# A change to a kernel

A Trainium2 kernel in raw Bass. Each change is traced through the code before it is run; then its result is given, and at the end why.

## The inputs

From the reference program:

~~~python
kernel_name = 'mk_gnn_resnorm_d2_gnn_r8_3687d6'
~~~

The reference program's inputs, by name, type and shape:

~~~text
x: float32 [12500, 64]
src: int32 [200000]
dst: int32 [200000]
edge_attr_64: float32 [200000, 64]
edge_weight: float32 [200000]
L1_gnn_WQ: float32 [64, 64]
L1_gnn_bQ: float32 [64]
L1_gnn_WK: float32 [64, 64]
L1_gnn_bK: float32 [64]
L1_gnn_WE: float32 [64, 64]
L1_gnn_bE: float32 [64]
L1_gnn_WV: float32 [64, 64]
L1_gnn_bV: float32 [64]
~~~

## The kernel

This version passes the check below. Parts that the changes do not touch are left out, as marked.

~~~python
import math
from contextlib import ExitStack
import concourse.bass as bass
from concourse import mybir
F32 = mybir.dt.float32
BF16 = mybir.dt.bfloat16
I32 = mybir.dt.int32
U32 = mybir.dt.uint32
ALU = mybir.AluOpType
ACT = mybir.ActivationFunctionType
AX = mybir.AxisListType.X
P = 128
STEPS = 10
# ... lines 14 to 16 left out
GT = 4
GE = GT * P
CG = 4
CT = CG * GT
CE = CG * GE
NB = 10
ROUND = 12582912.0
TILES = 1568
PAIRS = TILES // 2
RUN = 8
DENSE_TILES = 1088
# ... lines 28 to 31 left out
GROUP = 1024
TPI = 6
# ... lines 34 to 40 stand in the diff
CHUNKS = [(19, 0), (16, 2), (36, 1), (36, 1), (36, 1), (36, 1), (33, 1), (15, 1), (14, 1), (13, 1), (11, 1), (7, 1)]
SUM_CHUNKS = 2
# ... lines 43 to 47 left out
LN_BLOCKS = 14
KVQ_BLOCKS = 7
EDGE_BUFS = 6
KV_BUFS = 4
# ... lines 52 to 63 left out
def general(nc, ctx, sem, x, src, dst, edge_attr, edge_weight, WQ, bQ, WK, bK, WE, bE, WV, bV, out):
    N, D = x.shape
    E = src.shape[0]
    DH = D // HEADS
    NJ = -(-N // P // (2 * NB)) * 2 * NB
# ... lines 69 to 71 left out
    NT = P * NJ
# ... lines 73 to 76 left out
    NQ = EP // GE
    QB = -(-NQ // P)
    NT_TILES = NQ * GT
    WRAP = 2 * CG
    NODE_PAIRS = NJ // (2 * NB)
    NODE_BLOCKS = 2 * NODE_PAIRS
# ... lines 83 to 87 left out
    node_rows = nc.dram_tensor("any_node_rows", [NT, D], F32).ap()
    edge_rows = nc.dram_tensor("edge_rows", [EP + P, D], F32).ap()
# ... lines 90 to 105 left out
    src_idx = sb("src_idx", [P, (NQ + WRAP) * GT], I32)
# ... lines 107 to 109 left out
    rows_in = sb("rows_in", [P, 2, CT, D])
# ... lines 111 to 133 left out
    first = sb("first", [P, 1])
# ... lines 135 to 190 left out
    class EdgeSems:
        def __init__(self, name, parts):
            def one(what):
                return sem(f"{what}_{name}")
            def pair(what):
                return [sem(f"{what}_{name}{b}") for b in range(2)]
# ... lines 197 to 213 left out
    S_ATT = EdgeSems("att", 1)
# ... lines 215 to 249 left out
    def run_sp(sp):
# ... lines 251 to 266 left out
        for b, to in ((bK, w_kvq[D:D + 1, 0:D]), (bV, w_kvq[D:D + 1, D:2 * D]), (bQ, w_kvq[D:D + 1, 2 * D:3 * D]), (bE, w_e[D:D + 1, :])):
            sp.dma_start(to, b.rearrange("(p f) -> p f", p=1)).then_inc(loaded_w, 16)
# ... lines 269 to 275 left out
        def zero_ends(S, F):
            rows, half = edge_rows, P // 2
            end = rows.shape[0] - P
            for b in range(2):
                sp.dma_start(rows[end + b * half:end + (b + 1) * half, :], zeros[0:half, 0:D]).then_inc(S.rows_stored[b], 16)
        def load_same(S, b, at):
            rows = P if S is S_ATT else D
            sp.dma_start(same[0:rows, b, :], same_rows[at].partition_broadcast(rows)).then_inc(S.same_ready[b], 16)
# ... lines 284 to 298 left out
        def store_steps(S, F, parts):
# ... lines 300 to 303 left out
            sp.dma_start(node_rows_v, u_sb[:, :]).then_inc(S.node_stored, 16)
            for k0, n_steps in parts:
                with sp.Fori(0, n_steps) as kk:
# ... lines 307 to 310 left out
                    with sp.Fori(0, NODE_PAIRS) as j:
                        for b in range(2):
# ... lines 313 to 315 left out
                            sp.dma_start(node_rows_v[:, cols], u_sb[:, cols]).then_inc(S.node_stored, 16)
            for b in range(2):
                sp.wait_ge(S.same_ready[b], 16 * (1 + STEPS * n_pairs))
        store_steps(S_ALL, 0, ALL_PARTS)
        with sp.Fori(0, NODE_PAIRS) as j:
            for b in range(2):
                n = j * 2 + b
                sp.wait_ge(kvq_copied, n + 1)
                sp.dma_start(kv_rows_v[:, bass.ds(n * NB, NB), :], kvq_out[:, b, :, 0:2 * D]).then_inc(kvq_stored[b], 16)
# ... lines 325 to 331 left out
        def load_attr(b, at):
            for grp in range(CG):
                for a, of in enumerate((attr_rows_v, q_starts_v)):
                    sp.dma_start(attr_in[:, b, grp * GT:(grp + 1) * GT, a * D:(a + 1) * D],
                                 of[:, at(grp), :, :].rearrange("p g u f -> p (g u) f")).then_inc(attr_loaded[b], 16)
# ... lines 337 to 353 left out
    def run_pool(pool):
# ... lines 355 to 367 left out
        def gather_ends(S, k, F):
            for b in range(2):
                wait_count(pool, S.rows_stored[b], (k + 1) * (16 * (PAIRS - F)) + 16)
            with pool.Fori(0, NODE_PAIRS) as j:
                for b in range(2):
# ... lines 373 to 375 left out
                    for t in range(NB):
                        g.indirect_dma_start(out=ends_in[:, b, t, :], out_offset=None, in_=edge_rows,
                                             in_offset=bass.IndirectOffsetOnAxis(ap=end_st[:, b, t:t + 1].bitcast(U32), axis=0)).then_inc(S.ends_gathered[b], 16)
        def gather_steps(S, F, parts):
            n_pairs = PAIRS - F
            for part, (k0, n_steps) in enumerate(parts):
                with pool.Fori(0, n_steps) as kk:
                    k = kk + k0
                    wait_count(pool, S.node_stored, k * (16 * NODE_BLOCKS) + 16)
                    with pool.Fori(0, n_pairs) as i:
                        for b in range(2):
# ... lines 387 to 389 left out
                            for t in range(CT):
                                g.indirect_dma_start(out=rows_in[:, b, t, :], out_offset=None, in_=node_rows,
                                                     in_offset=bass.IndirectOffsetOnAxis(ap=src_st[:, b, t:t + 1].bitcast(U32), axis=0)).then_inc(S.gathered[part][b], 16)
# ... lines 393 to 403 left out
        with pool.Fori(0, PAIRS) as i:
            for b in range(2):
# ... lines 406 to 408 left out
                for t in range(CT):
                    g.indirect_dma_start(out=kv_in[:, b, t, :], out_offset=None, in_=kv_rows,
                                         in_offset=bass.IndirectOffsetOnAxis(ap=src_st[:, b, t:t + 1].bitcast(U32), axis=0)).then_inc(S_ATT.gathered[0][b], 16)
# ... lines 412 to 415 left out
        half = E // 32 * 16
# ... lines 417 to 495 left out
    def run_dve(dve):
# ... lines 497 to 512 left out
        for a, to in ((0, src_pf), (1, dst_pf), (2, w_p[:, 0:NT_TILES])):
# ... lines 514 to 686 left out
        def att_messages(i, first, last):
            for n in range(PG):
# ... lines 689 to 692 left out
                if g == 0:
                    dve.wait_ge(S_ATT.gathered[0][b], (i + 1) * (16 * CT))
# ... lines 695 to 721 left out
        with dve.Fori(0, NODE_PAIRS) as j:
            for b in range(2):
# ... lines 724 to 726 left out
                v.tensor_copy(end_st[:, b, :], end_idx[:, bass.ds((j * 2 + b + 2) * NB, NB)]).then_inc(S_ATT.end_staged, 1)
# ... lines 728 to 730 left out
    def run_pe(pe):
        for S in (S_ALL, S_ATT):
# ... lines 733 to 742 left out
        for nat in (src_f, dst_f, w_nat):
            for r in range(QB):
                rows = min(P, NQ - r * P)
# ... lines 746 to 772 left out
        def turn_steps(S, F, parts):
            n_pairs = PAIRS - F
            for k0, n_steps in parts:
                with pe.Fori(0, n_steps) as kk:
                    k = kk + k0
                    def pair(i):
# ... lines 779 to 849 left out
        at = (s + RUN / 2) * 2 * P / E
        slope = round(2 * N * at * 2 * P / E)
        first = round(N * at * at - P / 2 - slope * (RUN - 1) / 2)
# ... lines 853 to 862 left out
    at = lo
# ... lines 864 to 867 left out
def fast(nc, ctx, sem, run_sem, flag, flag_ready, x, src, dst, edge_attr, edge_weight, WQ, bQ, WK, bK, WE, bE, WV, bV, out):
    N, D = x.shape
    E = src.shape[0]
    DH = D // HEADS
    assert D == 64 and DH * HEADS == D
    NB = -(-N // P)
    NT = NB * P
    LAST = N - (NB - 1) * P
    NQ = TILES // 4
# ... lines 877 to 881 left out
    RUNS = window_starts(E, N, NT - P)
    BASE = [first + slope * r for _, n, first, slope in RUNS for r in range(n)]
# ... lines 884 to 887 left out
    ITERS = (TILES - DENSE_TILES) // TPI
# ... lines 889 to 891 left out
    SPILL_ROWS = SPILL * P
    GROUP_NODES = [HALF if g else NT for g in range(GROUPS)]
    GROUP_ROW = [TRASH_ROWS + sum(GROUP_NODES[:g]) + g * SPILL_ROWS for g in range(GROUPS)]
    DENSE_ROWS = GROUP_ROW[-1] + GROUP_NODES[-1] + SPILL_ROWS
# ... lines 896 to 900 left out
    GROUP_BLOCKS = [range(8 * g, min(8 * g + 8, DENSE_BLOCKS)) for g in range(GROUPS)]
# ... lines 902 to 905 left out
    node_rows = [nc.dram_tensor(f"node_rows{h}", [NT, D], F32).ap() for h in range(2)]
# ... lines 907 to 909 left out
    dense = nc.dram_tensor("dense", [DENSE_ROWS * GROUP, 1], F32).ap()
# ... lines 911 to 915 left out
    src_idx = sb("src_idx", [P, TILES], I32)
    w_tab = sb("w_tab", [P, TILES])
    rel = sb("rel", [P, TILES])
# ... lines 919 to 922 left out
    earlier = prior[:, P:2 * P]
    blank = sb("blank", [P, GROUP])
# ... lines 925 to 939 left out
    banks = ctx.enter_context(nc.psum_tensor("banks", [P, 8, 512], F32))
# ... lines 941 to 953 left out
    carve = Carver()
# ... lines 955 to 998 left out
    assert STREAMS * ROW + SPILL * 8 * P <= NB * D
    row_at = [(u_sb, 0), (arena, 0)], [(x_sb, 0), (arena, STREAMS * ROW)]
    row_in = [[z[:, at:at + STREAMS * ROW].rearrange("p (s e) -> p s e", s=STREAMS) for z, at in kinds] for kinds in row_at]
    nat_i = u_sb[:, 0:3 * QB * GE].rearrange("p (a r i) -> p a r i", a=3, i=GE)
    src_nat, dst_nat, w_nat = nat_i[:, 0].bitcast(I32), nat_i[:, 1].bitcast(I32), nat_i[:, 2]
# ... lines 1004 to 1009 stand in the diff
    rows_in = carve(ROWS, TPI, D)
    hot = carve(2, TPI, P)
    planes = carve(PLANES, 2, GROUP)
    spill_in = carve(2, SPILL, D)
    dense_sum = carve(3, 512)
# ... lines 1015 to 1020 stand in the diff
    kv_in = carve(KV_BUFS, 8, 2 * D)
    attr_in = carve(EDGE_BUFS, 8, D)
    q_in = carve(EDGE_BUFS, 4, D)
    dst_in = carve(EDGE_BUFS, 8 * P, dt=I32)
    dst_end = carve(8 * P, dt=I32)
# ... lines 1026 to 1035 left out
    carve.at = edges_end
# ... lines 1037 to 1040 left out
    bad_counted, bad_summed, pre, blank_set = sem("bad_counted"), sem("bad_summed"), sem("pre"), sem("blank_set")
# ... lines 1042 to 1050 left out
    spill_ready = sem("spill_ready")
    spill_written = sem("spill_written")
# ... lines 1053 to 1059 stand in the diff
    checks_made = sem("checks_made")
    key_stored = sem("key_stored")
# ... lines 1062 to 1077 left out
    node_first = sem("node_first")
    deg_vec = sem("deg_vec")
# ... lines 1080 to 1085 stand in the diff
    window_added = run_sem("window_added")
    window_read = run_sem("window_read")
    turned = run_sem("turned")
# ... lines 1089 to 1092 left out
    step_vec = run_sem("step_vec")
# ... lines 1094 to 1118 left out
    att_cleared = run_sem("att_cleared")
    steps_done = run_sem("steps_done")
# ... lines 1121 to 1134 stand in the diff
            upto = win[i + 1][0] if i + 1 < len(win) else NT
            while b < NB and (b + 1) * P <= upto:
                done[i].append(b)
                b += 1
# ... lines 1139 to 1145 stand in the diff
    DUE_UPTO = [0] * LOOPS
    for i, blocks in enumerate(DONE):
        at = i + 2 if i < ITERS - 3 else ITERS - 1 if i < ITERS - 1 else ITERS
        DUE[at] += blocks
        DUE_UPTO[at] = i + 1
    assert all(len(z) <= 4 for z in DUE)
# ... lines 1152 to 1166 left out
    merged, done_work = [], 0
    for z in FOLDED:
        merged.append(((done_work + work(z) / 2) / FOLDED_WORK, z))
        done_work += work(z)
    for r, z in enumerate(GROUP_ITEMS[0]):
        merged.append(((r + 0.5) / len(GROUP_ITEMS[0]) * RAW_SPAN, z))
    ITEMS = [z for at, z in sorted(merged)]
# ... lines 1174 to 1198 stand in the diff
        return k * PAIRS_PER + PAIRS_TO[m]
    def sum_slot(k, g):
# ... lines 1201 to 1208 left out
    def item_rows(item):
        kind, g, j = item
        at = GROUP_ROW[g] + (GROUP_NODES[g] if kind == "spill" else 0) + j * P
        return dense_v[at:at + P, :]
    UPDATES = []
    for i in range(LOOPS):
        late = [b for b in DUE[i] if b >= DENSE_BLOCKS]
        if late:
# ... lines 1217 to 1228 stand in the diff
    FOLD_ROUNDS = sum(n for n, near in CHUNKS[SUM_CHUNKS:])
    CHUNK_AT = [STREAMS * sum(n for n, near in CHUNKS[:c]) for c in range(len(CHUNKS))]
    assert len(ROUND_OF) == ROUNDS and all(n >= FAR + 2 for n, near in CHUNKS if not near)
    LOADS = [(c, i, min(LOAD_ROUNDS[CHUNKS[c][1]], CHUNKS[c][0] - i)) for c in CHUNK_ORDER for i in range(0, CHUNKS[c][0], LOAD_ROUNDS[CHUNKS[c][1]])]
    assert all(near == 1 for n, near in CHUNKS[SUM_CHUNKS:]) and STREAMS * FOLD_ROUNDS == FOLD_TILES
# ... lines 1234 to 1252 left out
    def clear(sp, g, c0, c1):
        at, rows = GROUP_ROW[g], GROUP_NODES[g] + SPILL_ROWS
        return sp.dma_start(dense_v[at:at + rows, c0:c1].rearrange("(j p) c -> p j c", p=P), blank[:, c0:c1].unsqueeze(1).broadcast_to([P, rows // P, c1 - c0]))
    def setup_sp(sp):
# ... lines 1257 to 1263 left out
        sp.dma_start(dense_v[0:1, :], blank[0:1, :]).then_inc(first_cleared, 16)
        clear(sp, GROUPS - 1, GROUP // 2, GROUP).then_inc(dense_cleared[GROUPS - 1][1], 16)
        sp.wait_ge(rows_loaded[0], 16)
        clear(sp, GROUPS - 1, 0, GROUP // 2).then_inc(dense_cleared[GROUPS - 1][0], 16)
        for g in range(GROUPS - 2, 0, -1):
            clear(sp, g, GROUP // 2, GROUP).then_inc(dense_cleared[g][1], 16)
            clear(sp, g, 0, GROUP // 2).then_inc(dense_cleared[g][0], 16)
        clear(sp, 0, 0, GROUP).then_inc(dense_cleared[0][0], 16)
        for to, of in ((w_kvq[0:D, 0:D], WK), (w_kvq[0:D, D:2 * D], WV), (w_kvq[0:D, 2 * D:3 * D], WQ)):
            sp.dma_start(to, of).then_inc(tables, 16)
        for to, of in ((w_kvq[D:D + 1, 0:D], bK), (w_kvq[D:D + 1, D:2 * D], bV), (w_kvq[D:D + 1, 2 * D:3 * D], bQ)):
            sp.dma_start(to, of.rearrange("(p f) -> p f", p=1)).then_inc(tables, 16)
# ... lines 1276 to 1284 left out
    def run_sp(sp):
        for k in range(STEPS):
            for m in range(LOADS_PER):
                n = k * LOADS_PER + m
                if n >= SLOTS:
                    k0, m0 = divmod(n - SLOTS, LOADS_PER)
# ... lines 1291 to 1298 stand in the diff
        for n in range(NB // KVQ_BLOCKS):
            sp.wait_ge(kvq_copied, n + 1)
# ... lines 1301 to 1323 left out
        for c in range(NB // LN_BLOCKS):
            sp.wait_ge(y_made, c + 1)
            j0, j1 = c * LN_BLOCKS, (c + 1) * LN_BLOCKS
            whole = min(j1, NB - 1)
            sp.dma_start(out[j0 * P:whole * P, :].rearrange("(j p) f -> p j f", p=P), u_sb[:, j0 * D:whole * D].rearrange("p (j f) -> p j f", f=D)).then_inc(y_stored, 16)
# ... lines 1329 to 1333 left out
    def setup_pool(pool):
# ... lines 1335 to 1349 left out
        for at, n, first, slope in RUNS:
# ... lines 1351 to 1356 left out
        gp = nc.gpsimd
        for r in range(ROUNDS):
# ... lines 1359 to 1371 left out
            if r == ROUNDS - FETCH_AT:
                pool.wait_ge(spill_named, 1)
                for of, to in ((src, spill_src), (dst, spill_dst), (edge_weight, spill_w)):
                    for b in range(SPILL):
                        gp.indirect_dma_start(out=to[:, b:b + 1], out_offset=None, in_=of.rearrange("(e o) -> e o", o=1),
                                             in_offset=bass.IndirectOffsetOnAxis(ap=spill_edge[:, b:b + 1].bitcast(U32), axis=0)).then_inc(spill_fetched, 16)
            pool.wait_ge(adds_ready, ADDS_READY[r])
            for s, t in enumerate(round_tiles(r)):
                if i and not folded:
                    pool.wait_ge(added[s], 16 * r)
                if not CHUNKS[c][1]:
                    gp.indirect_dma_start(out=dense, out_offset=bass.IndirectOffsetOnAxis(ap=add_idx[:, t:t + 1].bitcast(U32), axis=0),
                                         in_=add_w[:, t:t + 1], in_offset=None, compute_op=ALU.add).then_inc(added[s], 16)
                else:
                    idx = add_idx if folded else dense_idx
                    gp.indirect_dma_start(out=dense, out_offset=bass.IndirectOffsetOnAxis(ap=idx[:, t:t + 1].bitcast(U32), axis=0),
                                         in_=add_w[:, t:t + 1], in_offset=None).then_inc(added[s], 16)
        pool.wait_ge(spill_ready, 1)
        for b in range(SPILL):
            gp.indirect_dma_start(out=dense, out_offset=bass.IndirectOffsetOnAxis(ap=spill_idx[:, b:b + 1].bitcast(U32), axis=0),
                                 in_=spill_w[:, b:b + 1], in_offset=None).then_inc(spill_written, 16)
    def run_pool(pool):
# ... lines 1394 to 1405 stand in the diff
                        gp.indirect_dma_start(out=spill_in[:, k % 2, b, :], out_offset=None, in_=node_rows[k % 2],
# ... lines 1407 to 1414 stand in the diff
        last.then_inc(att_tables, 1)
        for b in range(2):
            pool.wait_ge(kvq_stored[b], 16 * (NB // KVQ_BLOCKS))
        for a in range(ATT):
            if a >= KV_BUFS:
                pool.wait_ge(msg_made, a + 1 - KV_BUFS)
            for s in range(8):
                t = a * 8 + s
                gp.indirect_dma_start(out=kv_in[:, a % KV_BUFS, s, :], out_offset=None, in_=kv_rows,
                                     in_offset=bass.IndirectOffsetOnAxis(ap=src_idx[:, t:t + 1].bitcast(U32), axis=0)).then_inc(kv_gathered[a % KV_BUFS], 16)
    def setup_act(act):
# ... lines 1426 to 1429 left out
        def load_rows(n):
# ... lines 1431 to 1433 left out
            for a, of in enumerate((key_rows,) if c >= SUM_CHUNKS else (key_rows, edge_weight)):
                rows = of[at:at + size * STREAMS * P].rearrange("(s e) -> s e", s=STREAMS)[:, 0:(m + 2 * near) * P]
                act.dma_start(row_in[n % 2][a][:, :, 0:(m + 2 * near) * P], rows.partition_broadcast(P)).then_inc(rows_loaded[n % 2], 16)
# ... lines 1437 to 1439 left out
        for rnd in range(ROUNDS):
# ... lines 1441 to 1446 left out
            while n < hots_upto(rnd):
# ... lines 1448 to 1450 left out
                for t in range(HB):
                    col = n * HB + t
                    last = nc.scalar.activation(hot_hw[:, n % 2, t, :], hot_hi[:, n % 2, t, :], ACT.Copy, scale=w_tab[:, col:col + 1])
                last.then_inc(hots_scaled, 1)
                n += 1
        act.wait_ge(roots_in, 1)
        nc.scalar.activation(root[:, :, :], deg[:, :, :], ACT.Sqrt).then_inc(roots_out, 1)
# ... lines 1458 to 1465 stand in the diff
                act.wait_ge(unit_loaded[n % SLOTS], 16 * (n // SLOTS + 1))
# ... lines 1467 to 1474 stand in the diff
                act.wait_ge(sum_turned, sums_before(k, g))
            at = sum_slot(k, g)
            nc.scalar.activation(dense_sum[:, at, :], banks[:, at, :], ACT.Copy).then_inc(sum_copied, 1)
        def store(k, n):
            kind, i, what = UPDATES[n]
# ... lines 1480 to 1493 stand in the diff
        for c in range(NB // LN_BLOCKS):
            act.wait_ge(ln_in, c + 1)
# ... lines 1496 to 1540 left out
        at = P + 8 * BASE_TURNS + a % 2 * 8 * HEADS
        return banks[:, 7, at:at + 8 * HEADS].rearrange("p (t h) -> p t h", h=HEADS)
    def by_node(z, j0, j1):
        return z[:, j0 * D:j1 * D].rearrange("p (j f) -> p j f", f=D)
    def spread(z, n):
        return z.unsqueeze(2).broadcast_to([P, n, D])
    def setup_dve(dve):
# ... lines 1548 to 1552 left out
        v.memset(blank[:, :], 0.0).then_inc(blank_set, 1)
# ... lines 1554 to 1556 left out
        def copy_turned(n, to):
            to_v = to.rearrange("p (q u) -> p u q", u=4)
            for r in range(QB):
                rows = min(P, NQ - r * P)
                m = n * QB + r
                dve.wait_ge(nat_turned, m + 1)
                v.tensor_copy(to_v[:, :, r * P:r * P + rows], banks[:, m % 4, :].rearrange("p (u q) -> p u q", u=4)[:, :, 0:rows]).then_inc(nat_copied, 1)
# ... lines 1564 to 1597 left out
        half, edge = E // P, E % P
# ... lines 1599 to 1645 left out
        iota_ps = banks[:, 7, 0:P]
# ... lines 1647 to 1691 left out
        for rnd in range(ROUNDS):
# ... lines 1693 to 1698 left out
            if not near:
# ... lines 1700 to 1709 left out
                idx = add_idx[:, cols].rearrange("p (s i) -> p s i", s=STREAMS)[:, :, i]
# ... lines 1711 to 1785 left out
        fin(v.tensor_tensor(root[:, :, :], root[:, :, :], fix[:, :, :], ALU.mult))
        v.tensor_tensor(inv_in9[:, :], inv_in9[:, :], root[:, 1, :], ALU.mult)
# ... lines 1788 to 1794 stand in the diff
        v.tensor_scalar(spill_idx, spill_dst, GROUP.bit_length() - 1, None, ALU.logical_shift_right)
        v.tensor_scalar(spill_low, spill_dst, GROUP - 1, None, ALU.bitwise_and)
        late(v.tensor_tensor(spill_w, spill_w, spill_list[:, :, 2], ALU.mult))
        late(v.tensor_copy(spill_row[:, :, 1], spill_idx))
        late(v.scalar_tensor_tensor(spill_row[:, :, 1], spill_row[:, :, 1], float(HALF + SPILL_ROWS), spill_base, ALU.mult, ALU.add))
        late(v.tensor_scalar(spill_row[:, :, 1], spill_row[:, :, 1], float(DENSE_ROWS - 1), None, ALU.min))
# ... lines 1801 to 1811 left out
        dve.wait_ge(node_first, 16)
        v.tensor_scalar(flag[:, :], bad_all[:, 3:4], 0.0, None, ALU.is_gt).then_inc(flag_ready, 1)
# ... lines 1814 to 1825 stand in the diff
            win = banks[:, 5 + (k * LOOPS + i) % 2, :]
            first, size = WIN[i]
            old = WIN[i - 1][0] + WIN[i - 1][1] if i else first
# ... lines 1829 to 1834 left out
            for o, at, m in pieces(first, old, AGG):
                last = v.tensor_tensor(agg[:, at:at + m], win[:, o:o + m], agg[:, at:at + m], ALU.add)
            for o, at, m in pieces(old, first + size, AGG):
# ... lines 1838 to 1853 stand in the diff
            i3, o3 = spread(inv_in9[:, j0:j0 + m], m), spread(out_scale[:, j0:j0 + m], m)
            step(v.tensor_tensor(part, part, u3, ALU.add))
            step(v.tensor_tensor(part, part, i3, ALU.mult))
# ... lines 1857 to 1863 stand in the diff
            for i in range(LOOPS):
# ... lines 1865 to 1872 stand in the diff
                    parts = banks[:, 3 + (k * LOOPS + i) % 2, 0:256].rearrange("p (j f) -> p j f", f=D)
                    late = [b for b in done if b < DENSE_BLOCKS]
                    if late:
                        step(v.tensor_copy(carry[:, late[0] - FIRST_BLOCK:late[-1] + 1 - FIRST_BLOCK, :], parts[:, 0:len(late), :]))
                    if len(late) < len(done):
                        last = update(k, parts[:, len(late):len(done), :], done[len(late)], len(done) - len(late))
                        last.then_inc(updated, 1)
                        dve.wait_ge(updated, k * len(UPDATES) + UPDATED_AT[done[-1]] + 1)
                if i < ITERS:
# ... lines 1882 to 1889 stand in the diff
                    j0, m = GROUP_BLOCKS[g][0], len(GROUP_BLOCKS[g])
                    part = banks[:, sum_slot(k, g), 0:m * D].rearrange("p (j f) -> p j f", f=D)
                    if g == GROUPS - 1:
                        step(v.tensor_tensor(part[:, FIRST_BLOCK - j0:m, :], part[:, FIRST_BLOCK - j0:m, :], carry[:, :, :], ALU.add))
                    last = update(k, part, j0, m)
# ... lines 1895 to 1901 stand in the diff
            m = LN_BLOCKS
            norm(v.tensor_reduce(stat[:, 0, :], s3, AX, ALU.add))
# ... lines 1904 to 1915 left out
        for c in range(NB // LN_BLOCKS):
            j0, j1 = c * LN_BLOCKS, (c + 1) * LN_BLOCKS
# ... lines 1918 to 1927 left out
        def picks(a):
# ... lines 1929 to 1939 left out
            v.tensor_tensor(pick[:, a % 2, :].rearrange("p (r e) -> p r e", r=4), att_buf(a).rearrange("p (r e) -> p r e", r=4), base_ps.unsqueeze(2).broadcast_to([P, 4, 2 * P]), ALU.is_equal).then_inc(pick_made, 1)
            v.tensor_tensor(put[:, a % PUT_BUFS, :, :], iota_ps.unsqueeze(1).broadcast_to([P, 8, P]), rel[:, t].unsqueeze(2).broadcast_to([P, 8, P]), ALU.is_equal).then_inc(pick_made, 1)
# ... lines 1942 to 1951 left out
        def add_messages(a):
            win = banks[:, 5 + a % 2, :]
# ... lines 1954 to 1963 left out
        def finish(a):
# ... lines 1965 to 1967 left out
            if done:
                if a >= ATT:
                    dve.wait_ge(att_scattered, a + 1)
                j0, m = done[0], len(done)
# ... lines 1972 to 1995 left out
    def setup_pe(pe):
# ... lines 1997 to 1999 left out
        for nat in (dst_nf, src_nf, w_nat):
            if nat is w_nat:
                pe.wait_ge(w_loaded, 16 * 3)
            for r in range(QB):
                rows = min(P, NQ - r * P)
# ... lines 2005 to 2010 left out
        mm = nc.tensor.matmul
# ... lines 2012 to 2015 left out
        for n in range(HOT_BATCHES):
            if n == hots_upto(COUNTED_AT):
                pe.wait_ge(bad_counted, 1)
                mm(banks[0:1, 6, 0:1], bad[:, 6:7], ones[:, 0:1], start=True, stop=True, skip_group_check=True).then_inc(bad_summed, 1)
            if n == hots_upto(FOLD_ROUNDS - 1):
                pe.wait_ge(spill_counted, 1)
                mm(banks[:, 6, 0:1], earlier, spill_count[:, 0:1], start=True, stop=True, skip_group_check=True)
                mm(banks[0:1, 6, 8:10], ones[:, 0:1], spill_count[:, 0:2], start=True, stop=True, skip_group_check=True).then_inc(spill_based, 1)
# ... lines 2024 to 2045 left out
    def run_pe(pe):
        mm = nc.tensor.matmul
        asked = [0]
        def node_ready(k, b):
            if k == 0:
                if not asked[0]:
                    pe.wait_ge(node_init, 1)
                    asked[0] = 1
                return
            count = (k - 1) * len(UPDATES) + UPDATED_AT[b] + 1
            if count > asked[0]:
                pe.wait_ge(updated, count)
                asked[0] = count
# ... lines 2059 to 2063 left out
        def item(k, m):
            kind, g, j = ITEMS[m]
            n, q = k * LOADS_PER + m, pairs_before(k, m)
            first, last = m == FIRST_ITEM[g], m == LAST_ITEM[g]
            if first and sums_before(k, g):
                pe.wait_ge(sum_read, sums_before(k, g))
            if kind == "pair":
# ... lines 2071 to 2078 stand in the diff
            pe.wait_ge(unit_loaded[n % SLOTS], 16 * (n // SLOTS + 1))
            if kind == "raw":
                node_ready(k, j)
                u = by_block(k, j)
            else:
                pe.wait_ge(spill_gathered, 16 * SPILL * (k + 1))
                u = spill_in[:, k % 2, j, :]
# ... lines 2086 to 2096 stand in the diff
                win = banks[:, 5 + (k * LOOPS + i) % 2, :]
                if DUE[i]:
                    pe.wait_ge(window_added, k * ITERS + DUE_UPTO[i])
                    for c, b in enumerate(DUE[i]):
# ... lines 2101 to 2113 stand in the diff
                    at = sum_slot(k, g)
                    pe.wait_ge(sum_copied, sums_upto(k, g))
                    for c in range(4):
                        to = banks[:, at, :].rearrange("p (h c f) -> p c h f", h=2, c=4)[:, c, :]
                        last = nc.tensor.transpose(to, dense_sum[:, at, c * P:(c + 1) * P], ident[:, :])
# ... lines 2119 to 2160 left out
        for a in range(ATT + 2):
# ... lines 2162 to 2167 left out
            win = banks[:, 5 + a % 2, :]
# ... lines 2169 to 2246 left out
def kernel(**inputs):
# ... lines 2248 to 2253 left out
    for name in _INS:
        a = _np.ascontiguousarray(inputs[name])
        arrays[f"in_{name}_dram"] = a
        args.append(nc.dram_tensor(f"in_{name}_dram", a.shape, _mybir.dt.from_np(a.dtype), kind="ExternalInput").ap())
    for i, (shape, dtype) in enumerate(_OUTS):
        dt = _mybir.dt.from_np(_np.dtype(dtype))
        args.append(nc.dram_tensor(f"out_{i}_dram", shape, dt, kind="ExternalOutput").ap())
# ... lines 2261 to 2264 left out
~~~

## The check

Each version is built for the chip and then run in the instruction-level simulator with its race detector on. The run must end, and the outputs must be finite and agree with the reference within bounds. A version can fail by a data race, a semaphore race, a deadlock, NaN or inf, wrong values, a read of memory that it has not written, or a refusal by the build. The simulator fills memory that was never written with NaN and refuses most reads of bytes that still belong to an earlier tile.

## Change 1, to the kernel above

~~~diff
--- before.py
+++ after.py
@@ -34,7 +34,10 @@
 SLOTS = 7
 PLANES = 4
 ROWS = 6
-DENSE_ITERS = 78
+DENSE_ITERS = 80
+DENSE_LEAD = 5
+EARLY = 2
+LATE_FROM = 92
 RAW_SPAN = 0.92
 AGG = 16 * P
 STREAMS = 4
@@ -1004,6 +1007,15 @@
     nat_f = x_sb[:, 0:3 * QB * GE].rearrange("p (a r i) -> p a r i", a=3, i=GE)
     src_nf, dst_nf, key_nf = nat_f[:, 0], nat_f[:, 1], nat_f[:, 2]
     low_ni = nat_f[:, 0].bitcast(I32)
+    def windows(first_pair, n, per):
+        win, off = [], []
+        for i in range(n):
+            b = BASE[first_pair + i * per:first_pair + (i + 1) * per]
+            win.append((b[0], min(b[-1] + P, NT) - b[0]))
+            off.append([z - b[0] for z in b])
+            assert b[-1] + P - b[0] <= 256
+        return win, off
+    WIN, OFF = windows(DENSE_TILES // 2, ITERS, TPI // 2)
     carve = Carver()
     agg = carve(AGG)
     ring = carve(SLOTS, GROUP)
@@ -1015,6 +1027,17 @@
     carry = carve(LATE, D)
     u_other = carve(NB * D)
     u_of = [u_sb[:, :], u_other]
+    EARLY_TILES = EARLY * TPI
+    LATE_SRC = NB - LATE_FROM
+    LATE_W = max(n for first, n in WIN[:EARLY])
+    early_idx = carve(EARLY_TILES, dt=I32)
+    early_w = carve(EARLY_TILES)
+    early_src = carve(EARLY_TILES)
+    late_rel = carve(LATE_SRC, EARLY_TILES)
+    late_half = [carve(LATE_SRC // 2, EARLY, LATE_W), w_tab[:, 0:LATE_SRC // 2 * EARLY * LATE_W].rearrange("p (j a c) -> p j a c", j=LATE_SRC // 2, a=EARLY)]
+    late_dst = blank[:, 0:TPI * P].rearrange("p (s c) -> p s c", s=TPI)
+    late_src = u_other[:, (NB - TPI * P // D) * D:NB * D].rearrange("p (s c) -> p s c", s=TPI)
+    assert LATE_SRC % 2 == 0 and LATE_SRC // 2 * EARLY * LATE_W <= DENSE_TILES and LATE_W <= 2 * P and LATE_SRC >= 4
     steps_end = carve.at
     carve = Carver()
     carve(AGG)
@@ -1053,7 +1076,6 @@
     spill_vec = sem("spill_vec")
     spill_gathered = run_sem("spill_gathered")
     planes_act = run_sem("planes_act")
-    planes_dve = run_sem("planes_dve")
     pair_used = run_sem("pair_used")
     tables = sem("tables")
     key_made = sem("key_made")
@@ -1080,6 +1102,10 @@
     unit_loaded = [run_sem(f"unit_loaded{n}") for n in range(SLOTS)]
     unit_used = run_sem("unit_used")
     node_stored = run_sem("node_stored")
+    late_stored = run_sem("late_stored")
+    early_made = run_sem("early_made")
+    late_hots = run_sem("late_hots")
+    late_made = run_sem("late_made")
     gathered = [run_sem(f"gathered{n}") for n in range(ROWS)]
     hot_made = run_sem("hot_made")
     scattered = run_sem("scattered")
@@ -1121,14 +1147,6 @@
     ones_row = run_sem("ones_row_x1")
     y_made = run_sem("y_made")
     y_stored = run_sem("y_stored")
-    def windows(first_pair, n, per):
-        win, off = [], []
-        for i in range(n):
-            b = BASE[first_pair + i * per:first_pair + (i + 1) * per]
-            win.append((b[0], min(b[-1] + P, NT) - b[0]))
-            off.append([z - b[0] for z in b])
-            assert b[-1] + P - b[0] <= 256
-        return win, off
     def finished(win, first_block):
         done, b = [[] for _ in win], first_block
         for i in range(len(win)):
@@ -1139,7 +1157,6 @@
             assert len(done[i]) <= 4
         assert b == NB
         return done
-    WIN, OFF = windows(DENSE_TILES // 2, ITERS, TPI // 2)
     DONE = finished(WIN, FIRST_BLOCK)
     LOOPS = ITERS + 1
     DUE = [[] for _ in range(LOOPS)]
@@ -1174,25 +1191,26 @@
     ALL_WORK = sum(work(z) for z in ITEMS)
     ITEM_AT, done_work = [], 0
     for z in ITEMS:
-        ITEM_AT.append(done_work * DENSE_ITERS // ALL_WORK)
+        at = done_work * DENSE_ITERS // ALL_WORK
+        ITEM_AT.append(at - DENSE_LEAD - (1 if at < DENSE_LEAD else 0))
         done_work += work(z)
     LOADS_PER = len(ITEMS)
     PAIRS_PER = sum(1 for z in ITEMS if z[0] == "pair")
     UNITS_PER = LOADS_PER - PAIRS_PER
     PAIRS_TO = [sum(1 for z in ITEMS[:m] if z[0] == "pair") for m in range(LOADS_PER + 1)]
-    ITEMS_IN = [[m for m in range(LOADS_PER) if ITEM_AT[m] == i] for i in range(LOOPS)]
-    assert all(sum(1 for m in z if ITEMS[m][0] == "pair") <= PLANES for z in ITEMS_IN)
+    def items_in(k, i):
+        if k == 0 and i == 0:
+            return [(0, m) for m in range(LOADS_PER) if ITEM_AT[m] <= 0]
+        here = [(k, m) for m in range(LOADS_PER) if ITEM_AT[m] == i]
+        return here + [(k + 1, m) for m in range(LOADS_PER) if ITEM_AT[m] == i - LOOPS and k + 1 < STEPS]
     LAST_ITEM = [max(m for m in range(LOADS_PER) if ITEMS[m][1] == g) for g in range(GROUPS)]
     FIRST_ITEM = [min(m for m in range(LOADS_PER) if ITEMS[m][1] == g) for g in range(GROUPS)]
     GROUP_AT = {ITEM_AT[LAST_ITEM[g]] + 1: g for g in range(GROUPS)}
     assert len(GROUP_AT) == GROUPS
     GROUP_ORDER = [GROUP_AT[i] for i in sorted(GROUP_AT)]
-    def plane_by_dve(q, half):
-        return False
-    def dve_planes(q):
-        return 0
+    LATE_JOBS = EARLY * LATE_SRC
     def act_planes(q):
-        return 2 * q - dve_planes(q)
+        return 2 * q
     def units_before(k, m):
         return k * UNITS_PER + m - PAIRS_TO[m]
     def pairs_before(k, m):
@@ -1217,12 +1235,15 @@
             UPDATES.append(("tail", i, late))
         if i in GROUP_AT:
             UPDATES.append(("dense", i, GROUP_AT[i]))
-    assert max(GROUP_AT) < LOOPS
+    assert max(GROUP_AT) < LOOPS - DENSE_LEAD
     UPDATED_AT = {}
     for n, (kind, i, what) in enumerate(UPDATES):
         for b in (what if kind == "tail" else GROUP_BLOCKS[what]):
             UPDATED_AT[b] = n
     assert len(UPDATED_AT) == NB
+    EARLY_STORES = sum(1 for kind, i, what in UPDATES if kind == "dense" or what[-1] < LATE_FROM)
+    LATE_STORES = len(UPDATES) - EARLY_STORES
+    assert all(kind == "dense" or what[0] >= LATE_FROM or what[-1] < LATE_FROM for kind, i, what in UPDATES)
     ROUNDS = DENSE_TILES // STREAMS
     CHUNK_ORDER = list(range(len(CHUNKS) - 1, SUM_CHUNKS - 1, -1)) + list(range(SUM_CHUNKS))
     ROUND_OF = [(c, i) for c in CHUNK_ORDER for i in range(CHUNKS[c][0])]
@@ -1291,8 +1312,6 @@
                     if ITEMS[m0][0] == "pair":
                         q = pairs_before(k0, m0)
                         sp.wait_ge(planes_act, act_planes(q + 1))
-                        if plane_by_dve(q, 1):
-                            sp.wait_ge(planes_dve, dve_planes(q + 1))
                     else:
                         sp.wait_ge(unit_used, units_before(k0, m0) + 1)
                 sp.dma_start(ring[:, n % SLOTS, :], item_rows(ITEMS[m])).then_inc(unit_loaded[n % SLOTS], 16)
@@ -1394,12 +1413,16 @@
         gp = nc.gpsimd
         for k in range(STEPS):
             if k:
-                pool.wait_ge(node_stored, 16 * k * len(UPDATES))
+                pool.wait_ge(node_stored, 16 * k * EARLY_STORES)
+            if k == 1:
+                pool.wait_ge(early_made, 1)
             for i in range(ITERS):
                 n = k * ITERS + i
+                if k and i == EARLY:
+                    pool.wait_ge(late_stored, 16 * k * LATE_STORES)
                 if n >= ROWS:
                     pool.wait_ge(scattered, n + 1 - ROWS)
-                if i == 1:
+                if i == EARLY:
                     if k >= 2:
                         pool.wait_ge(unit_used, (k - 1) * UNITS_PER)
                     for b in range(SPILL):
@@ -1407,8 +1430,11 @@
                                              in_offset=bass.IndirectOffsetOnAxis(ap=spill_src[:, b:b + 1].bitcast(U32), axis=0)).then_inc(spill_gathered, 16)
                 for s in range(TPI):
                     t = DENSE_TILES + i * TPI + s
-                    gp.indirect_dma_start(out=rows_in[:, n % ROWS, s, :], out_offset=None, in_=node_rows[k % 2],
-                                         in_offset=bass.IndirectOffsetOnAxis(ap=src_idx[:, t:t + 1].bitcast(U32), axis=0)).then_inc(gathered[n % ROWS], 16)
+                    rows, idx = node_rows[k % 2], src_idx[:, t:t + 1]
+                    if k and i < EARLY:
+                        rows, idx = rows[0:LATE_FROM * P, :], early_idx[:, t - DENSE_TILES:t - DENSE_TILES + 1]
+                    gp.indirect_dma_start(out=rows_in[:, n % ROWS, s, :], out_offset=None, in_=rows,
+                                         in_offset=bass.IndirectOffsetOnAxis(ap=idx.bitcast(U32), axis=0)).then_inc(gathered[n % ROWS], 16)
         pool.wait_ge(steps_done, 1)
         for at, n, first, slope in RUNS:
             last = pool.iota(base_p[:, at:at + n], pattern=[[slope, n]], base=first, channel_multiplier=1, allow_small_or_imprecise_dtypes=True)
@@ -1458,8 +1484,8 @@
         act.wait_ge(node_init, 1)
         act.dma_start(node_rows[0].rearrange("(j p) f -> p j f", p=P), u_sb[:, :].rearrange("p (j f) -> p j f", f=D)).then_inc(node_first, 16)
     def run_act(act):
-        def expand(k, i):
-            for m in ITEMS_IN[i]:
+        def expand(step, i):
+            for k, m in items_in(step, i):
                 if ITEMS[m][0] != "pair":
                     continue
                 n, q = k * LOADS_PER + m, pairs_before(k, m)
@@ -1467,8 +1493,7 @@
                 if q >= PLANES:
                     act.wait_ge(pair_used, q + 1 - PLANES)
                 for half in range(2):
-                    if not plane_by_dve(q, half):
-                        nc.scalar.activation(planes[:, q % PLANES, half, :], ring[:, n % SLOTS, :], ACT.Relu, scale=-1.0 if half else 1.0).then_inc(planes_act, 1)
+                    nc.scalar.activation(planes[:, q % PLANES, half, :], ring[:, n % SLOTS, :], ACT.Relu, scale=-1.0 if half else 1.0).then_inc(planes_act, 1)
         def copy_sum(k, g):
             act.wait_ge(unit_used, units_before(k, LAST_ITEM[g]) + 1)
             if sums_before(k, g):
@@ -1480,14 +1505,17 @@
             act.wait_ge(updated, k * len(UPDATES) + n + 1)
             blocks = GROUP_BLOCKS[what] if kind == "dense" else what
             j0, m = blocks[0], len(blocks)
-            act.dma_start(node_rows[(k + 1) % 2][j0 * P:(j0 + m) * P, :].rearrange("(j p) f -> p j f", p=P), by_node(u_of[(k + 1) % 2], j0, j0 + m)).then_inc(node_stored, 16)
+            act.dma_start(node_rows[(k + 1) % 2][j0 * P:(j0 + m) * P, :].rearrange("(j p) f -> p j f", p=P), by_node(u_of[(k + 1) % 2], j0, j0 + m)).then_inc(late_stored if blocks[0] >= LATE_FROM else node_stored, 16)
         for k in range(STEPS):
             stored = 0
             for i in range(LOOPS):
-                expand(k, i)
+                if i or not k:
+                    expand(k, i)
                 if i in GROUP_AT:
                     copy_sum(k, GROUP_AT[i])
-                while k + 1 < STEPS and stored < len(UPDATES) and UPDATES[stored][1] <= (i if i >= DENSE_ITERS else i - 2):
+                if i == LOOPS - 1 and k + 1 < STEPS:
+                    expand(k + 1, 0)
+                while k + 1 < STEPS and stored < len(UPDATES) and UPDATES[stored][1] <= (i if i == LOOPS - 1 else i - 2):
                     store(k, stored)
                     stored += 1
         kvq_at = 0
@@ -1788,7 +1816,6 @@
         fin(v.tensor_tensor(inv_out[:, :], inv_out[:, :], root[:, 0, :], ALU.mult))
         dve.wait_ge(x_loaded, 32)
         v.tensor_copy(out_scale[:, :], inv_out[:, :])
-        v.tensor_copy(banks[:, 7, P:P + 1], blank[:, 0:1])
         fin(v.tensor_tensor(by_node(u_sb, 0, NB), by_node(x_sb, 0, NB), spread(inv_out[:, :], NB), ALU.mult))
         dve.sem_inc(node_init, 1)
         dve.wait_ge(spill_fetched, 16 * 3 * SPILL)
@@ -1814,12 +1841,12 @@
     def run_dve(dve):
         v = nc.vector
         iota_ps = banks[:, 7, 0:P]
-        zero_ps = banks[:, 7, P:P + 1].broadcast_to([P, GROUP])
         def hot_windows(n):
             k, i = divmod(n, ITERS)
             for s in range(TPI):
                 t = DENSE_TILES + i * TPI + s
-                last = v.tensor_scalar(hot[:, n % 2, s, :], iota_ps, rel[:, t:t + 1], w_tab[:, t:t + 1], ALU.is_equal, ALU.mult)
+                w = early_w[:, t - DENSE_TILES:t - DENSE_TILES + 1] if k and i < EARLY else w_tab[:, t:t + 1]
+                last = v.tensor_scalar(hot[:, n % 2, s, :], iota_ps, rel[:, t:t + 1], w, ALU.is_equal, ALU.mult)
             last.then_inc(hot_made, 1)
         def add_window(k, i):
             n = k * ITERS + i
@@ -1838,16 +1865,30 @@
                 last = v.tensor_copy(agg[:, at:at + m], win[:, old - first + o:old - first + o + m])
             last.then_inc(window_added, 1)
         step = Chain(dve, step_vec)
-        def expand(k, i):
-            for m in ITEMS_IN[i]:
-                if ITEMS[m][0] != "pair":
-                    continue
-                n, q = k * LOADS_PER + m, pairs_before(k, m)
-                if plane_by_dve(q, 1):
-                    dve.wait_ge(unit_loaded[n % SLOTS], 16 * (n // SLOTS + 1))
-                    if q >= PLANES:
-                        dve.wait_ge(pair_used, q + 1 - PLANES)
-                    v.scalar_tensor_tensor(planes[:, q % PLANES, 1, :], ring[:, n % SLOTS, :], -1.0, zero_ps, ALU.mult, ALU.max).then_inc(planes_dve, 1)
+        def early_tables():
+            z = slice(DENSE_TILES, DENSE_TILES + EARLY_TILES)
+            step(v.tensor_copy(early_src, src_idx[:, z]))
+            for j in range(LATE_SRC):
+                v.tensor_scalar(late_rel[:, j, :], early_src, -float((LATE_FROM + j) * P), None, ALU.add)
+            v.scalar_tensor_tensor(early_w, early_src, float(LATE_FROM * P), w_tab[:, z], ALU.is_lt, ALU.mult)
+            step(v.scalar_tensor_tensor(early_idx, early_src, float(LATE_FROM * P), early_src, ALU.is_lt, ALU.mult))
+            dve.sem_inc(early_made, 1)
+        def late_job(i):
+            n = i - 2
+            if n == 0:
+                early_tables()
+            if n >= 1:
+                dve.wait_ge(late_made, n)
+                a, j = divmod(n - 1, LATE_SRC)
+                to = late_half[j % 2][:, j // 2, a, 0:WIN[a][1]]
+                step(v.tensor_copy(to, banks[:, 3 + i % 2, 2 * P:2 * P + WIN[a][1]]))
+            if n < LATE_JOBS:
+                a, j = divmod(n, LATE_SRC)
+                if j == 0:
+                    for s in range(TPI):
+                        t = DENSE_TILES + a * TPI + s
+                        v.tensor_scalar(late_dst[:, s, :], iota_ps, rel[:, t:t + 1], w_tab[:, t:t + 1], ALU.is_equal, ALU.mult)
+                v.tensor_tensor(late_src, iota_ps.unsqueeze(1).broadcast_to([P, TPI, P]), late_rel[:, j, a * TPI:(a + 1) * TPI].unsqueeze(2).broadcast_to([P, TPI, P]), ALU.is_equal).then_inc(late_hots, 1)
         def update(k, part, j0, m):
             u3, new3 = by_node(u_of[k % 2], j0, j0 + m), by_node(u_of[(k + 1) % 2], j0, j0 + m)
             x3 = by_node(x_sb, j0, j0 + m)
@@ -1857,7 +1898,6 @@
             step(v.scalar_tensor_tensor(part, x3, ALPHA, part, ALU.mult, ALU.add))
             return v.tensor_tensor(new3, part, o3, ALU.mult)
         hot_windows(0)
-        expand(0, 0)
         for k in range(STEPS):
             if k == STEPS - 1:
                 v.memset(out_scale[:, :], 1.0)
@@ -1865,8 +1905,6 @@
                 n = k * ITERS + i
                 if i + 1 < ITERS or i == ITERS - 1 and k + 1 < STEPS:
                     hot_windows(n + 1)
-                if i + 1 < LOOPS:
-                    expand(k, i + 1)
                 done = DUE[i]
                 if done:
                     dve.wait_ge(turned, DUE_STAGES * k + sum(1 for z in DUE[:i + 1] if z))
@@ -1882,8 +1920,8 @@
                     add_window(k, i)
                     dve.wait_ge(window_added, n + 1)
                 dve.sem_inc(window_read, 1)
-                if i + 1 == LOOPS and k + 1 < STEPS:
-                    expand(k + 1, 0)
+                if k == 0 and 2 <= i <= LATE_JOBS + 2:
+                    late_job(i)
                 if i in GROUP_AT:
                     g = GROUP_AT[i]
                     dve.wait_ge(sum_turned, sums_upto(k, g))
@@ -1895,7 +1933,8 @@
                     last.then_inc(updated, 1)
                     dve.wait_ge(updated, k * len(UPDATES) + UPDATED_AT[j0] + 1)
                     dve.sem_inc(sum_read, 1)
-        dve.wait_ge(node_stored, 16 * (STEPS - 1) * len(UPDATES))
+        dve.wait_ge(node_stored, 16 * (STEPS - 1) * EARLY_STORES)
+        dve.wait_ge(late_stored, 16 * (STEPS - 1) * LATE_STORES)
         dve.sem_inc(steps_done, 1)
         norm = Chain(dve, ln_vec)
         def layernorm(y3, s3, nth):
@@ -2071,8 +2110,6 @@
                 node_ready(k, j)
                 node_ready(k, j + HALF_BLOCKS)
                 pe.wait_ge(planes_act, act_planes(q + 1))
-                if plane_by_dve(q, 1):
-                    pe.wait_ge(planes_dve, dve_planes(q + 1))
                 multiply(k, g, by_block(k, j), planes[:, q % PLANES, 0, :], first, False)
                 multiply(k, g, by_block(k, j + HALF_BLOCKS), planes[:, q % PLANES, 1, :], False, last).then_inc(pair_used, 1)
                 return
@@ -2086,11 +2123,19 @@
             multiply(k, g, u, ring[:, n % SLOTS, :], first, last).then_inc(unit_used, 1)
         def by_block(k, j):
             return u_of[k % 2][:, j * D:(j + 1) * D]
+        def late_product(i):
+            n = i - 3
+            a = n // LATE_SRC
+            pe.wait_ge(late_hots, n + 1)
+            for s in range(TPI):
+                at = 2 * P + OFF[a][s // 2]
+                last = mm(banks[:, 3 + i % 2, at:at + P], late_src[:, s, :], late_dst[:, s, :], start=s == 0, stop=s == TPI - 1, skip_group_check=True)
+            last.then_inc(late_made, 1)
         for k in range(STEPS):
             for i in range(LOOPS):
                 n = k * ITERS + i
-                for m in ITEMS_IN[i]:
-                    item(k, m)
+                for of, m in items_in(k, i):
+                    item(of, m)
                 free = k * LOOPS + i - 1
                 if free > 0:
                     pe.wait_ge(window_read, free)
@@ -2101,13 +2146,21 @@
                         at = b * P % AGG
                         last = mm(banks[:, 3 + (k * LOOPS + i) % 2, c * D:(c + 1) * D], agg[:, at:at + P], halves[:, :], start=True, stop=True, skip_group_check=True)
                     last.then_inc(turned, 1)
+                if k == 0 and 3 <= i < 3 + LATE_JOBS:
+                    late_product(i)
                 if i < ITERS:
                     pe.wait_ge(hot_made, n + 1)
                     pe.wait_ge(gathered[n % ROWS], 16 * TPI * (n // ROWS + 1))
                     for s in range(TPI):
                         h, o = s % 2, OFF[i][s // 2]
                         last = mm(win[h * D:(h + 1) * D, o:o + P], rows_in[:, n % ROWS, s, :], hot[:, n % 2, s, :],
-                                  start=s < 2, stop=s >= TPI - 2, tile_position=(0, h * D), skip_group_check=True)
+                                  start=s < 2, stop=s >= TPI - 2 and not (k and i < EARLY), tile_position=(0, h * D), skip_group_check=True)
+                    if k and i < EARLY:
+                        node_ready(k, NB - 1)
+                        for j in range(LATE_SRC):
+                            h = j % 2
+                            last = mm(win[h * D:(h + 1) * D, 0:WIN[i][1]], by_block(k, LATE_FROM + j), late_half[j % 2][:, j // 2, i, 0:WIN[i][1]],
+                                      start=False, stop=j >= LATE_SRC - 2, tile_position=(0, h * D), skip_group_check=True)
                     last.then_inc(scattered, 1)
                 if i in GROUP_AT:
                     g = GROUP_AT[i]
~~~

### Trace

1. Hunks in order.
- Constants: `DENSE_ITERS` 80, `DENSE_LEAD` 5, `EARLY` 2, `LATE_FROM` 92.
- `windows`/`WIN` move up.
- New carves: `early_idx`, `early_w`, `early_src`, `late_rel`, `late_half[0]`. New aliases: `late_half[1]` in `w_tab`, `late_dst` in `blank`, `late_src` in the tail of `u_other`.
- Semaphores: `planes_dve` goes; `late_stored`, `early_made`, `late_hots`, `late_made` are added.
- `ITEM_AT` shifts by the lead; `items_in` pulls items of step k+1 into step k.
- `EARLY_STORES`, `LATE_STORES` split the stores.
- SP: the `planes_dve` wait goes.
- Pool: the store waits are split, the spill gather moves to `i == EARLY`, early gathers use `early_idx`.
- ACT: `expand` order, store semaphore and store threshold change.
- DVE: the `zero_ps` write and `expand` go; `early_tables` and `late_job` use banks 3/4, columns 256 upward.
- PE: `late_product` and extra matmuls into `win` (banks 5/6).

2. Numbers. `ITERS` = (1568−1088)/6 = 80 and `LOOPS` = 81. `NB` is a multiple of 14 above 92, the smallest being 98. With 98, `LATE_SRC` = 6, `LATE_JOBS` = 12, and `late_src` covers blocks 86–97 of `u_other` (768/64 = 12 blocks). `late_job` then runs at i = 2..14 and `late_product` at i = 3..14, both for k = 0.

3. Removed blocks. `plane_by_dve` always returned False, so no `planes_dve` wait was ever emitted, and `zero_ps` had only the dead reader. Both removals cost nothing.

4. Counts of `late_hots` and `late_made`. DVE job n increments `late_hots` for n = 0..11, and PE product n waits for `n + 1`. DVE job n ≥ 1 waits `late_made >= n`, and product n−1 supplies it. DVE at i = 3 (n = 1) needs PE's product at i = 3, which needs DVE i = 2 and `window_read >= 2`, given after DVE i = 1. There is no cycle. The overwrite of `late_src` and `late_dst` in job n follows `wait_ge(late_made, n)`.

5. Banks 3/4 between `late_job` and PE. DVE job at loop i reads bank `3 + i % 2`. PE's next write there is at i+2: the `DUE` turn and `late_product(i+2)`. `window_read >= i+1` is incremented before `late_job(i)`, so it does not cover that read.
- `late_product(i+2)` waits `late_hots >= i`, which comes from job i+1, after the copy and its `step` wait.
- The `DUE[i+2]` turn waits `window_added >= DUE_UPTO[i+2]` = i+1, only the add of loop i, which precedes `late_job(i)`. But PE loop i+1 ran `late_product(i+1)`, waiting `late_hots >= i−1`, from job n = i−2 at loop i, issued after the stepped copy. That closes i ≤ 13.
- Last job, i = 14 (n = 12), reads bank 3 and does not increment `late_hots`. PE at i = 16 waits `window_read >= 15`, given after DVE loop 14's window but before `late_job(14)`, and `window_added >= 15`, also earlier. PE loop 15 waits `hot_made >= 16`, from `hot_windows(16−1)` issued at the start of DVE loop 14, again earlier. The `hot_made >= 17` wait of loop 16 stands after the turn. No printed DVE→PE wait covers this read.

6. Correction to step 5. `window_read` counts one per DVE loop, starting with loop 0, so it reaches `free` = i−1 after DVE loop i−2. For PE i = 16 that is loop 14, as stated, and the gap stands. For earlier loops the `late_hots` chain does the closing, as traced.

7. Does PE write bank 3 at i = 16, k = 0? Only if `DUE[16]` = `DONE[14]` is non-empty. The slope is about 2N·at·256/E with E ≤ 200704 and N ≈ 12500. At pair ≈ 590, at ≈ 0.75, giving about 24 nodes per pair and 72 per loop. A block finishes in roughly every second loop. The exact `DONE` depends on lines left out.
- Position estimate: E ≈ 200000, N = 12500. The window start at loop 15 is pair 544+45 = 589, at = 0.7539, N·at² − 64 ≈ 7041. At loop 14, pair 586, at = 0.7501, it is ≈ 6969.
- The block edge 55·128 = 7040 lies between them by a margin of one node, so the estimate cannot decide `DONE[14]`.
- If `DONE[14]` is non-empty, the turn writes bank 3 columns 0..63 while DVE may still read columns 256 upward of the same bank. The Trainium skill, page "PSUM — Partial Sum Buffer", states that two engines on one bank and quadrant collide even at disjoint columns.

8. Other PE waits before that turn. Items at i = 15 and 16 wait on `planes_act` and `unit_loaded`; `node_ready` is spent for k = 0. `sum_read` is waited only at a group's first item. ACT's stores wait on `updated`, but a store at ACT loop i concerns updates ≤ i−2, so a plane for loop 16 implies at most DVE loop 13's updates. None of these orders `late_job(14)`.

9. The other direction: PE `late_product(i)` writes bank `3 + i % 2` while DVE reads `parts` of `DUE[i]` in the same bank. PE increments `turned` on the turn and then issues `late_product(i)` into that bank. DVE waits only `turned` and then reads `parts`, columns 0:256. The `late_made` wait comes later, in `late_job(i)`. For any i in 3..14 with `DUE[i]` non-empty, a PE write of columns 256+ and DVE's access to the same bank are unordered. `DUE[i]` = `DONE[i−2]` for i−2 in 1..12. The windows advance about 70 nodes per loop over twelve loops, so several blocks finish. DVE also writes there when `update` works in place on `part`. The bytes are disjoint, but bank and quadrants are the same, and PE's `late_hots` wait is already met by DVE's previous loop. This conflict does not depend on the fine estimate of step 7.

10. Written-bits. `start=s == 0` clears the bits of the whole bank without touching data, so `parts` keeps its values. Later s overwrite where the bit is clear. Columns 256+OFF+128 stay within 512 by the `<= 256` assert.

11. Same-engine neighbours. In `late_job(2)`, `late_rel` is written before the stepped `early_idx` instruction and read afterwards. `late_src` in job n ≥ 1 follows a step. The `early_idx` write converts fp32 to int32 in SBUF, exact below 2^24.

12. Aliases. `late_half[1]` uses `w_tab` columns below `DENSE_TILES`, by the assert, while the run reads t ≥ 1088. `u_other` blocks 86–97 are tail blocks updated near the end of step 0, long after loop 14. `blank` was a source of the setup clears; the lines ordering those clears before `late_dst` are left out.

13. Split stores. `node_stored` and `late_stored` are waited at full per-step totals. The dense groups lie below block 92, consistent with `EARLY_STORES`. Early gathers use index 0 for late sources, with weight 0, and row 0 has been stored. Stores for step k+1 wait on `updated`, which follows consumption of the gathers from that buffer. Lead items at loops 75–80 wait through `node_ready`; the group updates finish before loop 76 by the assert. The space total cannot be formed.

14. Weighing. The first fault is step 9. From about loop 3 of step 0, `late_product` writes bank 3 or 4 right after `turned`, with nothing ordering it against DVE's access to `parts` in that bank. Step 7 is a second, conditional conflict. Both concern disjoint columns, so a report depends on conflicts being judged per bank, as the check's wording suggests. No deadlock or numeric fault was found. The forecast is a PSUM bank conflict.

Verdict before the run: it fails with a data race (chance of passing: 30 in 100).

### Result

The version failed with a data race.

~~~text
PsumBankConflict: PSUM bank conflict (core 0): DVE READ(banks) and the earlier PE WRITE(banks) both use PSUM bank 3, partitions 0-31, and nothing orders them: the earlier instruction is PE instruction #3397 and engine DVE is only synchronized with PE instructions through #3391.
Prior Instruction I-80000 :  PE Matmult out=[dt.float32@banks_set+1836:[[4096, 128], [1, 128]]] in=[dt.float32@blank_set+640:[[1024, 128], [1, 128]], dt.float32@arena_set+29312:[[30720, 128], [1, 128]]] start_tensor_calc=False stop_tensor_calc=True tile_size=(128, 128) tile_position=(0, 0)  update:S[late_made]++1
Current Instruction I-53233 : DVE TensorCopy wait:S[turned]>=2 out=[dt.float32@arena_set+23104:[[30720, 128], [1, 64]]] in=[dt.float32@banks_set+1536:[[4096, 128], [1, 64]]]  update:S[step_vec]++1
~~~

## Trying a fix

Step 9 found it: PE #3397, updating `late_made`, is the last of six `late_product` matmuls after turn #3391; DVE's `parts` copy waits only for `turned`, in bank 3. The product must precede the turn. Step 5's uncovered read in `late_job(14)` needs `window_read` afterwards.

~~~diff
--- before.py
+++ after.py
@@ -1920,7 +1920,7 @@
                     add_window(k, i)
                     dve.wait_ge(window_added, n + 1)
-                dve.sem_inc(window_read, 1)
                 if k == 0 and 2 <= i <= LATE_JOBS + 2:
                     late_job(i)
+                dve.sem_inc(window_read, 1)
                 if i in GROUP_AT:
                     g = GROUP_AT[i]
@@ -2141,4 +2141,6 @@
                     pe.wait_ge(window_read, free)
                 win = banks[:, 5 + (k * LOOPS + i) % 2, :]
+                if k == 0 and 3 <= i < 3 + LATE_JOBS:
+                    late_product(i)
                 if DUE[i]:
                     pe.wait_ge(window_added, k * ITERS + DUE_UPTO[i])
@@ -2147,6 +2149,4 @@
                         last = mm(banks[:, 3 + (k * LOOPS + i) % 2, c * D:(c + 1) * D], agg[:, at:at + P], halves[:, :], start=True, stop=True, skip_group_check=True)
                     last.then_inc(turned, 1)
-                if k == 0 and 3 <= i < 3 + LATE_JOBS:
-                    late_product(i)
                 if i < ITERS:
                     pe.wait_ge(hot_made, n + 1)
~~~

`turned` now follows `late_product(i)`, and `window_read` covers each job's bank read before PE returns two loops later. No count changes. No cycle arises: DVE's late job needs only a product that PE issued before that loop's window matmuls. The turn clears written-bits, not product data. The main risk is a second fault in the later steps, in lead items, split stores or early gathers, which the first run did not reach. Chance of passing: 66 in 100.

The patched version passed the check.

The run confirms that the patched version passes; it was not run on a chip. The patch cures the fault. The fix says that the product must precede the turn, which is too strict: a DVE wait for `late_made` to reach i−2 before its access to `parts` would order the pair as well. The moved `window_read` orders more than needed: up to loop 13 the `late_hots` waits already cover the reads, and the read in `late_job(14)` needs it only if `DUE[16]` is non-empty. That hunk's cover for the last read rests on the left-out `Chain` waiting after the copy. No run tested either hunk alone.

## Why change 1 failed

The deciding rule is in the Trainium skill, page "PSUM — Partial Sum Buffer", and the message agrees: two engines on one bank and quadrant collide even at disjoint columns. Before the change no printed matmul of that loop followed the turn into its bank, so `turned` covered DVE's read. A chip would raise the collision error and could read wrong data whenever the two overlap (not run).

The trace in hindsight. Step 9 decided it and named the reported pair. Step 1 is loose in "`early_tables` and `late_job` use banks 3/4": `early_tables` touches no bank, and only `late_job` reads columns 256 upward on DVE.

Step 13 is false in "Lead items at loops 75–80": negative `ITEM_AT` values run from −6 to −2, so with `LOOPS` 81 the loops are 75–79.

Step 2 guessed `NB` = 98; the offsets support it, since `late_src` ends at 29440 and 29440 − 6272 = 23168 = 23104 + 64, the end of the `carry` block written.

Step 7 rested on a position estimate, and steps 12 and 13 on left-out lines. The results leave `DONE[14]` open. In the patched version PE's `window_read` wait at i = 16 follows `late_job(14)`, so that read is ordered whether or not the turn exists.

Step 14's doubt is settled: conflicts are judged per bank and partitions, not per column. Its "as the check's wording suggests" has no support, since the check names data races and says nothing of banks.

To carry over. When new matmuls are placed in spare columns of a PSUM bank that another engine reads, check that they are not issued after the increment the reader waits on, unless another wait, on either engine, orders them against the read. Order is needed per bank and quadrant, not per column.
